# A change to a kernel

A Trainium2 kernel in raw Bass. Each change is traced through the code before it is run; then its result is given, and at the end why.

## The inputs

From the reference program:

~~~python
kernel_name = 'mk_vit_tower_cls_d4_tok_img768_r4_d547cc'
~~~

The reference program's inputs, by name, type and shape:

~~~text
x: float32 [8, 3, 128, 128]
cls_tok: float32 [1, 1, 192]
L0_tok_w_patch: float32 [768, 192]
L0_tok_b_patch: float32 [192]
L0_tok_g1: float32 [192]
L0_tok_beta1: float32 [192]
L0_tok_w_qkv: float32 [192, 2304]
L0_tok_w_out: float32 [768, 192]
L0_tok_b_out: float32 [192]
L0_tok_g2: float32 [192]
L0_tok_beta2: float32 [192]
L0_tok_w_ff1: float32 [192, 768]
L0_tok_b_ff1: float32 [768]
L0_tok_w_ff2: float32 [768, 192]
L0_tok_b_ff2: float32 [192]
L0_attn_Wq: float32 [192, 768]
L0_attn_Wk: float32 [192, 768]
L0_attn_Wv: float32 [192, 384]
L0_attn_Wg: float32 [192, 384]
L0_attn_Wo: float32 [384, 192]
L0_attn_gn_weight: float32 [384]
L0_attn_gn_bias: float32 [384]
L0_ffn_router_w: float32 [16, 192]
L0_ffn_w1: float32 [192, 3072]
L0_ffn_w2: float32 [3072, 192]
L1_attn_W_Q: float32 [12, 192, 64]
L1_attn_b_Q: float32 [12, 64]
L1_attn_W_K: float32 [12, 192, 64]
L1_attn_b_K: float32 [12, 64]
L1_attn_W_V: float32 [12, 192, 64]
L1_attn_b_V: float32 [12, 64]
L1_attn_W_O: float32 [12, 64, 192]
L1_attn_b_O: float32 [192]
L1_ffn_router_w: float32 [192, 8]
L1_ffn_w1: float32 [8, 192, 768]
L1_ffn_w2: float32 [8, 768, 192]
L2_attn_w_qkv: float32 [576, 192]
L2_attn_b_qkv: float32 [576]
L2_attn_w_proj: float32 [192, 192]
L2_attn_b_proj: float32 [192]
L2_ffn_fc1_w: float32 [768, 192]
L2_ffn_fc1_b: float32 [768]
L2_ffn_fc2_w: float32 [192, 768]
L2_ffn_fc2_b: float32 [192]
L2_ffn_gate_pair: float32 [6, 2, 192]
L2_ffn_atom_in_w: float32 [5, 768, 192]
L2_ffn_atom_in_b: float32 [5, 768]
L2_ffn_atom_out_w: float32 [5, 192, 768]
L2_ffn_atom_out_b: float32 [5, 192]
L2_ffn_balance_bias: float32 [6, 2]
L3_attn_w_q: float32 [8, 192, 96]
L3_attn_w_k: float32 [8, 192, 96]
L3_attn_w_v: float32 [8, 192, 96]
L3_attn_w_o: float32 [8, 96, 192]
L3_attn_rel_emb: float32 [8, 199, 96, 1]
L3_ffn_slots: float32 [64, 192]
L3_ffn_scale: float32 [64]
L3_ffn_fc1_weight: float32 [64, 192, 768]
L3_ffn_fc1_bias: float32 [64, 768]
L3_ffn_fc2_weight: float32 [64, 768, 192]
L3_ffn_fc2_bias: float32 [64, 192]
L3_ffn_norm_weight: float32 [192]
~~~

## The kernel

This version passes the check below. Parts that the changes do not touch are left out, as marked.

~~~python
from contextlib import ExitStack
import numpy as np
import concourse.bass as bass
from concourse import mybir
F32 = mybir.dt.float32
BF16 = mybir.dt.bfloat16
F32R = mybir.dt.float32r
I32 = mybir.dt.int32
ALU = mybir.AluOpType
ACT = mybir.ActivationFunctionType
AX = mybir.AxisListType
B = 8
PATCHES = 64
T = PATCHES + 1
N = B * T
HALF = N // 2
D = 192
KC, KP = 2, 96
MLP = 768
HC = MLP // 128
SLOTS = 64
EPS = 1e-5
WARM = 8
E0, E1, ATOMS, NCLS = 16, 8, 5, 6
WIDTHS0 = [128] * 8 + [256] * 8
NC_TOK = NCLS * B
# ... lines 27 to 35 left out
RESIDENT = dict(
    ones=128, ident=128, group_ones=128,
# ... lines 38 to 53 left out
    at, out = 0, {}
# ... lines 55 to 61 left out
        self.sem, self.base, self.total = sem, 0, 0
    def take(self, total):
        part = Signal(self.sem)
        part.base, part.total = self.base, total
        self.base += total
        return part
    def at(self, n):
        assert 1 <= n <= self.total, (n, self.total)
        return self.sem, self.base + n
class Order:
    def __init__(self, sem):
        self.sem, self.n = sem, 0
# ... lines 74 to 101 left out
def norm_stage(e, gamma=None, beta=None, split=True):
# ... lines 103 to 112 left out
    hi, lo = (t[:, :, :].rearrange("p k (u n) -> p k u n", u=2) for t in (e.xn_hi, e.xn_lo))
# ... lines 114 to 130 left out
    def vector(dve):
        def low_half(u):
            dve.wait_ge(*high.at(u + 1))
            dve.tensor_tensor(lo[:, :, u, :], xn[:, :, u, :], hi[:, :, u, :], ALU.subtract).then_inc(low.sem, 1)
# ... lines 135 to 155 left out
    def scalar(act):
# ... lines 157 to 164 left out
        for u in range(parts):
            act.wait_ge(*xn_ready.at(u + 1))
            act.activation(hi[:, :, u, :], xn[:, :, u, :], ACT.Copy).then_inc(high.sem, 1)
    e.add(tensor=tensor, vector=vector, scalar=scalar)
def project_stage(e, units, ready, first=None):
# ... lines 170 to 173 left out
    def tensor(pe):
        def product(i, u):
            rows, parts, _, _ = units[i]
# ... lines 177 to 194 left out
    def scalar(act):
        for i in range(0, n, 2):
            rows, _, dst, bias = units[i]
# ... lines 198 to 200 left out
    def vector(dve):
        for i in range(1, n, 2):
            rows, _, dst, bias = units[i]
            dve.wait_ge(*ps_ready.at(i + 1))
            src = e.ps[0:rows, 2 * (i % 4):2 * (i % 4) + 2, 0:HALF]
            if bias is None:
                dve.tensor_copy(halves(dst), src).then_inc(by_dve.sem, 1)
            else:
                dve.tensor_scalar(halves(dst), src, bias, None, ALU.add).then_inc(by_dve.sem, 1)
    e.add(tensor=tensor, scalar=scalar, vector=vector)
def split_weights(e, weights, ready):
    n = len(weights)
    high_ready, low_ready = e.sig["ffn_up_hi"].take(n), e.sig["ffn_up_lo"].take(n)
    before = e.h_ready
    def part(half, i):
        rows = weights[i].shape[2]
# ... lines 217 to 220 left out
    def high(act, i):
        act.activation(part(e.down_high, i), weights[i], ACT.Copy).then_inc(high_ready.sem, 1)
# ... lines 223 to 238 left out
    def products(pe, i, u, dst):
        wh, wl = part(e.down_high, i), part(e.down_low, i)
        for k in range(KC):
            xh, xl = e.xn_hi[:, k, u * HALF:(u + 1) * HALF], e.xn_lo[:, k, u * HALF:(u + 1) * HALF]
            for m, (w, x) in enumerate(((wh, xh), (wh, xl), (wl, xh))):
                last = pe.matmul(dst, w[:, k, :], x, start=(k == 0 and m == 0), stop=(k == KC - 1 and m == 2))
# ... lines 245 to 247 left out
    e.add(scalar=first_scalar)
    return v
def project_split_stage(e, v, units):
# ... lines 251 to 270 left out
    def scalar(act):
        for i in range(n):
            act.wait_ge(*ps_ready.at(i + 1))
            if i % 2 == 0:
                act.activation(halves(units[i][1]), banks(i), ACT.Copy).then_inc(by_act.sem, 1)
# ... lines 276 to 281 left out
    e.add(tensor=tensor, scalar=scalar, gpsimd=v.gpsimd, vector=vector)
def rotate_stage(e, v, units, perm, ready):
    n = len(units)
    split_ready = e.split_ready
    sig = lambda name: e.sig["rot_" + name].take(n)
    x_ps, x_sb, x_hi, x_lo = sig("ps"), sig("x"), e.sig["ffn_hid_hi"].take(n), e.sig["ffn_hid_lo"].take(n)
    swapped, cosed, sined, turned = sig("swapped"), sig("cosed"), sig("sined"), sig("turned")
    perm_ready = e.sig["rot_perm"].take(1)
    e.rotated = turned.at(n)
# ... lines 291 to 322 left out
    def scalar(act):
        for i in range(n):
# ... lines 325 to 332 left out
            act.activation(xh[:, i % 2, :], x[:, i % 2, :], ACT.Copy).then_inc(x_hi.sem, 1)
# ... lines 334 to 337 left out
    def cos_gpsimd(pool, i):
        pool.wait_ge(*x_sb.at(i + 1))
        if i >= 2:
            pool.wait_ge(*turned.at(i - 1))
# ... lines 342 to 345 left out
    def vector(dve):
# ... lines 347 to 352 left out
        for i in range(n):
# ... lines 354 to 356 left out
            if i >= 1:
                dve.wait_ge(*turned.at(i))
# ... lines 359 to 364 left out
            dve.tensor_tensor(units[i][3], xcos[:, i % 2, :], xsin[:, :], ALU.add).then_inc(turned.sem, 1)
    v.after_low = cos_gpsimd
    e.add(tensor=tensor, scalar=scalar, gpsimd=gpsimd, vector=vector)
def attention_stage(e, kind, wv, ready, q_of, k_of, heads, dv, scale, t0=0, b_v=None, causal=None, bias=None,
# ... lines 369 to 379 left out
    z_ready, p_ready = e.sig["att_z"].take(soft), e.sig["att_p"].take(soft)
# ... lines 381 to 383 left out
    if kind == "softmax":
        s_read = z_ready
# ... lines 386 to 399 left out
    def tensor(pe):
# ... lines 401 to 421 left out
        def turn(b):
# ... lines 423 to 425 left out
            for i in range(hh):
                for par in range(2):
                    last = pe.transpose(e.ps[0:tn, 4 + par, i * tn:(i + 1) * tn],
                                        z[0:tn, b % 2, par, i * tn:(i + 1) * tn], e.ident[0:tn, 0:tn])
            last.then_inc(pt_ps.sem, 1)
        def outputs(b):
# ... lines 432 to 435 left out
            for i in range(hh):
                for par in range(2):
                    h = 2 * i + par
                    rows = slice(64 * par, 64 * par + 64) if paired else slice(0, dv)
                    last = pe.matmul(e.ps[rows, 6 + par, i * tn:(i + 1) * tn], vb[0:tn, b % 2, h * dv:(h + 1) * dv],
# ... lines 441 to 451 left out
    def scalar(act):
        def values(b):
# ... lines 454 to 456 left out
            src = e.ps[0:tn, 2:2 + vg, 0:384]
            dst = vb[0:tn, b % 2, 0:vw].rearrange("p (g n) -> p g n", g=vg)
            act.activation(dst, src, ACT.Copy).then_inc(v_sb.sem, 1)
        def turned(b):
# ... lines 461 to 463 left out
            act.activation(pt[0:tn, b % 2, :, 0:hh * tn], e.ps[0:tn, 4:6, 0:hh * tn], ACT.Copy)\
               .then_inc(pt_sb.sem, 1)
        for i in range(B + lag):
            if i >= lag and not retention:
                turned(i - lag)
            if i < B:
                values(i)
                if not retention:
                    act.wait_ge(*z_ready.at(i + 1))
# ... lines 473 to 482 left out
    def vector(dve):
        def before(b):
            dve.wait_ge(*s_ps.at(b + 1))
            src = e.ps[0:tn, 0:2, 0:hh * tn]
            if retention:
                if b >= 2:
                    dve.wait_ge(*o_ps.at(b - 1))
                dve.tensor_tensor(pt[0:tn, b % 2, :, 0:hh * tn], src, mask, ALU.mult).then_inc(s_read.sem, 1)
# ... lines 491 to 493 left out
            if kind == "softmax":
                src4 = src.rearrange("p u (h n) -> p u h n", n=tn)
                e.dve_order.settle(dve, dve.tensor_reduce(e.mx[0:tn, :, 0:hh], src4, AX.X, ALU.max))
                dve.tensor_tensor(zv(b), src4, bc(e.mx[0:tn, :, 0:hh], b), ALU.subtract).then_inc(z_ready.sem, 1)
                return
            if kind == "causal":
                for par in range(2):
                    last = dve.scalar_tensor_tensor(
                        out=zv(b)[:, par], in0=src[:, par].rearrange("p (h n) -> p h n", n=tn),
# ... lines 503 to 509 left out
            else:
                for par in range(2):
                    last = dve.scalar_tensor_tensor(out=z[0:tn, b % 2, par, 0:hh * tn], in0=src[:, par],
# ... lines 513 to 516 left out
            dve.tensor_tensor(zv(b), zv(b), bc(e.mx[0:tn, :, 0:hh], b), ALU.subtract).then_inc(z_ready.sem, 1)
# ... lines 518 to 522 left out
        def outputs(b):
            dve.wait_ge(*o_ps.at(b + 1))
            for par in range(2):
                src = (e.ps[64 * par:64 * par + 64, 6 + par, 0:hh * tn] if paired
                       else e.ps[0:dv, 6 + par, 0:hh * tn]).rearrange("p (h n) -> p h n", n=tn)
                dst = (e.oT[64 * par:64 * par + 64, 0:hh, cols(b)] if paired
                       else e.oT[0:dv, par:2 * hh:2, cols(b)])
                if b_v is None:
                    last = dve.tensor_copy(dst, src)
                else:
                    own = b_v[64 * par:64 * par + 64, :].unsqueeze(2).to_broadcast([64, hh, tn])
                    last = dve.tensor_tensor(dst, src, own, ALU.add)
# ... lines 535 to 545 left out
    e.add(tensor=tensor, scalar=scalar, gpsimd=gpsimd, vector=vector)
# ... lines 547 to 557 left out
    e.add(tensor=tensor, vector=lambda dve: add_halves(e, dve, ps_ready, added, 4, bias))
    e.h_ready, e.h_half = [added.at(2)], [added.at(1)]
def ffn_stage(e, first, entries, func, bias=None, out_bias=None, expert_of=None, ready=(), add=None, beside=None):
    n = entries * HC
    sig = lambda name, count=n: e.sig["ffn_" + name].take(count)
    up_ps, acted, down, out = sig("up"), sig("act"), sig("down", n - 1), sig("out", 2)
# ... lines 564 to 567 left out
    for i in range(entries):
        e.up_used.append(up_ps.at(HC * (i + 1)))
        e.down_used.append(down.at(HC * (i + 1)) if i < entries - 1 else out.at(2))
    split_ready = e.split_ready
    def up_w(c):
        w = e.w_up[:, (first + c // HC) % RING, :].rearrange("p (k n) -> p k n", k=KC)
        return w[:, :, 128 * (c % HC):128 * (c % HC) + 128]
    def down_w(c):
        return e.w_down[:, (first + c // HC) % RING, D * (c % HC):D * (c % HC) + D]
# ... lines 577 to 582 left out
    def load(eng, loaded, c):
        if c % HC == 0:
            entry = first + c // HC
            eng.wait_ge(loaded[entry % RING], 16 * (entry // RING + 1))
    def tensor(pe):
# ... lines 588 to 595 left out
        def dn(c):
# ... lines 597 to 607 left out
            if c < n - 1:
                last.then_inc(down.sem, 1)
# ... lines 610 to 625 left out
    def scalar(act):
        def high_up(c):
# ... lines 628 to 630 left out
            act.activation(up_half(e.up_high, c), up_w(c), ACT.Copy).then_inc(up_hi.sem, 1)
        for c in range(min(3, n)):
            high_up(c)
        for c in range(n + 1):
            if c < n:
                act.wait_ge(*up_ps.at(c + 1))
                if c >= 4:
                    act.wait_ge(*down.at(c - 3))
                act.activation(halves(hid(c)), e.ps[:, 2 * (c % 2):2 * (c % 2) + 2, 0:HALF], func,
                               bias=0.0 if bias is None else bias[:, c:c + 1]).then_inc(acted.sem, 1)
            if c >= 1:
                act.wait_ge(*gated.at(c))
                act.activation(e.hid_high[:, (c - 1) % 4, :], hid(c - 1), ACT.Copy).then_inc(hid_hi.sem, 1)
# ... lines 644 to 656 left out
    def vector(dve):
        def high_down(c):
            load(dve, e.down_loaded, c)
            if c >= 4:
                dve.wait_ge(*down.at(c - 3))
# ... lines 662 to 681 left out
    e.add(tensor=tensor, scalar=scalar, gpsimd=gpsimd, vector=vector)
    e.h_ready, e.h_half = ([added.at(1)], None) if add else ([added.at(2)], [added.at(1)])
def router_stage(e, router, experts, topk):
    lg_ps, z_ready, p_ready = e.sig["rt_ps"].take(1), e.sig["att_z"].take(1), e.sig["att_p"].take(1)
    g_ready = e.sig["rt_g"].take(1)
    turned, hi_ready, lo_ready = e.sig["rt_turned"].take(1), e.sig["rt_hi"].take(1), e.sig["rt_lo"].take(1)
# ... lines 688 to 695 left out
    lg = e.ps[0:T, 0, 0:B * experts].rearrange("p (b x) -> p b x", b=B)
    def bc(ap):
        return ap.unsqueeze(2).to_broadcast([T, B, experts])
    def tensor(pe):
        pe.wait_ge(*xn_ready)
        for b in range(B):
            for k in range(KC):
                last = pe.matmul(lg[:, b, :], e.xn[:, k, b * T:(b + 1) * T],
# ... lines 704 to 706 left out
        for b in range(B):
            last = pe.matmul(e.ps[0:experts, 6 + b // 4, (b % 4) * T:(b % 4 + 1) * T], pv[:, b, :],
                             e.ident[0:T, 0:T], start=True, stop=True)
        last.then_inc(turned.sem, 1)
# ... lines 711 to 721 left out
    def scalar(act):
        act.wait_ge(*z_ready.at(1))
        act.activation(pv, pv, ACT.Exp).then_inc(p_ready.sem, 1)
        for x in range(0, experts, 2):
            act.wait_ge(*rep_ps.at(x + 1))
            act.activation(halves(e.gates[:, x, :]), e.ps[:, 2 * (x % 4):2 * (x % 4) + 2, 0:HALF], ACT.Copy)\
               .then_inc(by_act.sem, 1)
    def vector(dve):
        dve.wait_ge(*lg_ps.at(1))
        e.dve_order.settle(dve, dve.tensor_reduce(sm[:, :], lg, AX.X, ALU.max))
        dve.tensor_tensor(pv, lg, bc(sm[:, :]), ALU.subtract).then_inc(z_ready.sem, 1)
# ... lines 733 to 746 left out
        dve.wait_ge(*turned.at(1))
        src = e.ps[0:experts, 6:8, 0:HALF]
        dve.tensor_copy(halves(gt[0]), src).then_inc(hi_ready.sem, 1)
        dve.wait_ge(*hi_ready.at(1))
        dve.tensor_tensor(halves(gt[1]), src, halves(gt[0]), ALU.subtract)\
# ... lines 752 to 756 left out
    e.add(tensor=tensor, scalar=scalar, vector=vector)
def build(nc, a, scratch, out):
    e = Env()
    e.scratch = scratch
    with ExitStack() as ctx:
# ... lines 762 to 773 left out
        def field(name, rows=128):
            at, n = res_at[name]
            return res[0:rows, at:at + n]
        def packed(stage, name, rows=128):
            at, n = pack_at[stage][0][name]
            return pack_buf[("tok", "ret", "rope", "quant", "rel").index(stage) % 2][0:rows, at:at + n]
        e.field, e.packed = field, packed
        e.ones, e.ident = field("ones"), field("ident")
        w_up = sb("w_up", [128, RING, KC * MLP])
        e.w_up = w_up[0:KP, :, :]
        e.w_down = sb("w_down", [128, RING, HC * D])
# ... lines 785 to 793 left out
        big = [sb(n, [128, 8, N]) for n in ("q_or_gates", "k_or_gates")]
        e.hid_high, e.hid_low = over(("hid_high", [128, 4, N]), ("hid_low", [128, 4, N]))
        big.append(sb("o_or_patches", [128, 8, N]))
        e.qT, e.kT, e.oT = big
        e.big = big
# ... lines 799 to 801 left out
        def part_of(buf):
            def part(at, rows, shape):
# ... lines 804 to 807 left out
                return buf[0:rows, at:at + n].rearrange(f"p ({names}) -> p {names}",
# ... lines 809 to 831 left out
        e.ps = ctx.enter_context(nc.psum_tensor("ps", [128, 8, 512], F32))
# ... lines 833 to 838 left out
        e.sig = {n: Signal(sem(n)) for n in names}
# ... lines 840 to 849 left out
        def add(**k):
            for name, f in k.items():
                progs[name].append(f)
        e.add = add
        e.a = a
        e.nc = nc
        e.sem = sem
# ... lines 857 to 862 left out
        def first_vector(dve):
            e.dve_order.settle(dve, dve.memset(e.eps[:, :], EPS))
            dve.wait_ge(e.res_loaded, 16)
            dve.tensor_copy(e.one_hot[:, :], e.ident[0:E0, 0:E0])
# ... lines 867 to 870 left out
        add(scalar=first_scalar, vector=first_vector, tensor=first_tensor, gpsimd=first_gpsimd)
# ... lines 872 to 926 left out
    e.add(scalar=scalar)
def kc(ap, width):
    return lambda k, lo=0, hi=width: ap[:, k * width + lo:k * width + hi]
# ... lines 930 to 943 left out
def stage_tok_attn(e):
# ... lines 945 to 948 left out
    project_split_stage(e, v, [(128, dst[:, c, :]) for dst in (e.qT, e.kT) for c in range(6)])
# ... lines 950 to 959 left out
    def add(dve, added):
        for j in range(KC):
            last = dve.scalar_tensor_tensor(
                out=halves(e.h[:, j, :]), in0=e.ps[0:KP, 4 + 2 * j:6 + 2 * j, 0:HALF],
                scalar=e.field("tok_b_ff2")[0:KP, j:j + 1], in1=halves(e.h[:, j, :]), op0=ALU.add, op1=ALU.add)
        e.dve_order.settle(dve, last)
        hv = e.h[:, :, :].rearrange("p k (b t) -> p k b t", t=T)
        dve.tensor_copy(hv[:, :, :, 0], e.field("cls", KP).unsqueeze(2).to_broadcast([KP, KC, B]))\
           .then_inc(added.sem, 1)
    ffn_stage(e, ENTRY_TOK, 1, ACT.Gelu, e.field("tok_b_ff1"), add=add)
def stage_retention(e):
    pk = lambda n, rows=128: e.packed("ret", n, rows)
# ... lines 972 to 976 left out
    rotate_stage(e, v, [(None, pk("cos_" + n), pk("sin_" + n), dst[:, c, :])
                        for n, dst in (("q", e.qT), ("k", e.kT)) for c in range(6)], pk("perm"), [loaded])
# ... lines 979 to 1021 left out
    def scalar(act):
# ... lines 1023 to 1025 left out
        act.activation(mean[:, :], e.ps[:, 7, 0:G], ACT.Sqrt, bias=e.eps[:, :], scale=1.0 / (64 * T))\
# ... lines 1027 to 1030 left out
    e.add(tensor=tensor, scalar=scalar, vector=vector)
# ... lines 1032 to 1034 left out
def gates_view(e):
    class G:
        def __getitem__(self, key):
            p, x, t = key
            return e.big[x // 8][p, x % 8, t]
# ... lines 1040 to 1048 left out
def stage_rope_attn(e):
    pk = lambda n, rows=128: e.packed("rope", n, rows)
# ... lines 1051 to 1055 left out
    rotate_stage(e, v, [(e.field(bn)[:, c:c + 1], pk("cos"), pk("sin"), dst[:, c, :])
                        for bn, dst in (("b_q", e.qT), ("b_k", e.kT)) for c in range(6)], pk("perm"), [loaded])
# ... lines 1058 to 1063 left out
def rel_bias(e):
    summed = e.sig["rb_sum"].take(1)
# ... lines 1066 to 1077 left out
def stage_moe1(e):
# ... lines 1079 to 1090 left out
    ffn_stage(e, ENTRY_MOE1, E1, ACT.Gelu, expert_of=lambda c: c // HC, ready=e.gated, beside=beside)
    e.add(scalar=bias_write)
# ... lines 1093 to 1095 left out
def quant_weights(e):
# ... lines 1097 to 1099 left out
    at = [e.pack_at["quant"][1]]
    def ints(rows, n):
        lo = at[0]
        at[0] += n // 2
        return spare[0:rows, lo:lo + n // 2].bitcast(BF16)
# ... lines 1105 to 1113 left out
    def step(dve, n):
        if n == 0:
            dve.wait_ge(e.pack_loaded[1], 32)
            dve.tensor_copy(v.ident16, e.ident)
# ... lines 1118 to 1120 left out
        do = lambda ins: e.dve_order.settle(dve, ins)
        do(dve.tensor_reduce(scale, w, AX.X, ALU.max, apply_absolute_value=True))
        do(dve.tensor_scalar(scale, scale, 1.0 / QMAX, EPS_Q, ALU.mult, ALU.max))
        do(dve.reciprocal(inverse, scale))
        do(dve.tensor_scalar(w, w, inverse, ROUND, ALU.mult, ALU.add))
        last = dve.tensor_scalar(w_int, w, ROUND, QMAX, ALU.subtract, ALU.min)
# ... lines 1127 to 1130 left out
def stage_quant(e):
# ... lines 1132 to 1134 left out
    x_int = e.big[0][0:KP, 6, :].bitcast(BF16)
    qkv16 = e.big[1][:, 3:8, :].rearrange("p c n -> p (c n)").bitcast(BF16)[:, 0:9 * N]\
        .rearrange("p (c n) -> p c n", c=9)
    ctx16 = qkv16[:, 0:PADC, :]
    raw = lambda c: (e.big[0][:, c, :] if c < 6 else e.big[1][:, c - 6, :])
    ctx = e.big[2][:, 0:PADC, :]
# ... lines 1141 to 1169 left out
    def w_scalar(act):
        act.wait_ge(*wT_ps.at(1))
        for b in range(3):
            n = min(1024, 2 * 9 * 128 - 1024 * b)
            act.activation(wT[:, 1024 * b:1024 * b + n], ps16(4 + b)[0:KP, 0:n], ACT.Copy)
        act.wait_ge(*wT_ps.at(2))
        act.activation(wpT, ps16(7)[:, 0:PADC * D], ACT.Copy).then_inc(wT_sb.sem, 1)
    norm_stage(e, split=False)
    x_ready = e.xn_ready
    e.add(tensor=w_tensor, scalar=w_scalar)
    e.add(scalar=e.bias_read)
# ... lines 1181 to 1201 left out
    e.add(vector=x_vector, gpsimd=peak_gpsimd(1))
# ... lines 1203 to 1261 left out
    e.add(tensor=proj_tensor, scalar=proj_scalar)
    e.add(vector=r_vector, scalar=r_scalar, gpsimd=peak_gpsimd(2))
# ... lines 1264 to 1266 left out
    spare_rows = e.big[0][0:T, 0:3, :].rearrange("p c n -> p (c n)")
# ... lines 1268 to 1318 left out
    def scalar(act):
        def values(b):
# ... lines 1321 to 1323 left out
            act.activation(v16[:, 384 * (b % 2):384 * (b % 2) + 384], ps16(4)[0:T, 0:384], ACT.Copy)\
# ... lines 1325 to 1328 left out
        for b in range(B):
# ... lines 1330 to 1332 left out
            act.activation(e16, bufs(b)[2], ACT.Copy).then_inc(sg["e16"].sem, 1)
# ... lines 1334 to 1336 left out
            act.activation(eT.rearrange("p (i n) -> p i n", i=12),
                           ps16(5)[0:T, 0:792].rearrange("p (i n) -> p i n", i=12)[:, :, 0:T], ACT.Copy)\
               .then_inc(sg["eT_sb"].sem, 1)
            act.wait_ge(*sg["o_ps"].at(b + 1))
            act.activation(ctx[:, :, b * T:b * T + T], e.ps[:, 6, 0:PADC * T].rearrange("p (c n) -> p c n", c=PADC),
                           ACT.Copy).then_inc(sg["o_sb"].sem, 1)
# ... lines 1343 to 1411 left out
    e.add(tensor=tensor, scalar=scalar, gpsimd=gpsimd, vector=vector)
# ... lines 1413 to 1443 left out
    e.add(vector=c_vector, gpsimd=peak_gpsimd(3), tensor=c_tensor)
    e.h_ready, e.h_half = [added.at(1)], None
    e.pack_b_free = e.h_ready
def stage_routes(e):
    norm_stage(e)
    x_ready = e.xn_ready
    R = 2
    part = e.part_of(e.big[1][:, :, :].rearrange("p c n -> p (c n)"))
    do = lambda dve, ins: e.dve_order.settle(dve, ins)
    cl = part(1600, KP, [KC, NCLS, B])
    prod = part(1700, KP, [KC, R, NCLS, B])
    c2 = part(1900, KP, [KC, NC_TOK])
    gw = e.field("gate_pair", KP).rearrange("p (k r n) -> p k r n", k=KC, r=R)
    gw2 = part(2000, KP, [KC, R * NCLS])
    lens = part(2030, 128, [NC_TOK + R * NCLS])
    lg = part(2100, 128, [R, NCLS, B])
    m = part(2200, 128, [NCLS, B])
    gate = part(2300, 128, [R, NCLS, B])
    H = [part(2400 + 288 * r, 128, [HC, NCLS, B]) for r in range(R)]
    pre = [part(3000 + 288 * i, 128, [HC, NCLS, B]) for i in range(2)]
    res = [part(3600 + 96 * r, KP, [KC, NCLS, B]) for r in range(R)]
    hv = e.h[:, :, :].rearrange("p k (b t) -> p k t b", t=T)
    xv = e.xn[:, :, :].rearrange("p k (b t) -> p k t b", t=T)
    sq_ready, dots, lens_ready = e.sig["g_sq"].take(1), e.sig["g_dots"].take(1), e.sig["g_lens"].take(1)
    z_ready, p_ready = e.sig["att_z"].take(1), e.sig["att_p"].take(1)
    def g_tensor(pe):
# ... lines 1470 to 1481 stand in the diff
        dve.wait_ge(*x_ready)
        do(dve, dve.tensor_copy(cl, xv[:, :, 0:NCLS, :]))
        for k in range(KC):
            dve.tensor_tensor(prod[:, k], cl[:, k].unsqueeze(1).to_broadcast([KP, R, NCLS, B]),
                              gw[:, k].unsqueeze(3).to_broadcast([KP, R, NCLS, B]), ALU.mult)
# ... lines 1487 to 1499 stand in the diff
        both = lambda ap: ap.unsqueeze(1).to_broadcast([128, R, NCLS, B])
        dve.tensor_tensor(lg, lg, both(m), ALU.subtract).then_inc(z_ready.sem, 1)
        dve.wait_ge(*p_ready.at(1))
        do(dve, dve.tensor_tensor(m, lg[:, 0], lg[:, 1], ALU.add))
        do(dve, dve.reciprocal(m, m))
        do(dve, dve.tensor_tensor(lg, lg, both(m), ALU.mult))
# ... lines 1506 to 1512 stand in the diff
                hp = e.h[:, j, u * HALF:(u + 1) * HALF].rearrange("p (b t) -> p b t", t=T)[:, :, NCLS:]
                last = dve.scalar_tensor_tensor(
                    out=hp, in0=e.ps[0:KP, 4 + 2 * j + u, 0:HALF].rearrange("p (b t) -> p b t", t=T)[:, :, NCLS:],
# ... lines 1516 to 1525 stand in the diff
        for a in range(ATOMS):
            entry = ENTRY_ATOM + a
            pe.wait_ge(e.up_loaded[entry % RING], 16 * (entry // RING + 1))
            if a >= 2:
                pe.wait_ge(*pre_ready.at(a - 1))
            w = e.w_up[:, entry % RING, :].rearrange("p (k n) -> p k n", k=KC)
            for c in range(HC):
                for k in range(KC):
                    last = pe.matmul(e.ps[:, a % 2, NC_TOK * c:NC_TOK * c + NC_TOK], w[:, k, 128 * c:128 * c + 128],
                                     cl[:, k].rearrange("p n b -> p (n b)"), start=(k == 0), stop=(k == KC - 1))
            last.then_inc(up.sem, 1)
        pe.wait_ge(*acted.at(ATOMS))
        for a in range(ATOMS):
            entry = ENTRY_ATOM + a
# ... lines 1540 to 1557 stand in the diff
            dve.wait_ge(*up.at(a + 1))
            if a >= 2:
                dve.wait_ge(*acted.at(a - 1))
            dve.tensor_tensor(pre[a % 2].rearrange("p c n b -> p c (n b)"),
# ... lines 1562 to 1568 stand in the diff
                                      ob[:, r].unsqueeze(3).to_broadcast([KP, KC, NCLS, B]), ALU.add))
            do(dve, dve.tensor_tensor(res[r], res[r], gate[0:KP, r].unsqueeze(1).to_broadcast([KP, KC, NCLS, B]),
                                      ALU.mult))
        do(dve, dve.tensor_tensor(res[0], res[0], res[1], ALU.add))
        dve.tensor_tensor(hv[:, :, 0:NCLS, :], hv[:, :, 0:NCLS, :], res[0], ALU.add).then_inc(added.sem, 1)
    e.add(tensor=tensor, scalar=scalar, vector=vector)
    e.h_ready, e.h_half = [added.at(1)], None
def stage_rel_attn(e):
    bias = e.zf[0:T, :, 0:4 * T]
    flipped, bias_sb = e.sig["rb_flip"].take(1), e.sig["rb_sb"].take(1)
    h_before = e.h_ready
    def b_vector(dve):
        dve.wait_ge(*flipped.at(1))
        for u in range(2):
            for par in range(2):
                last = dve.tensor_copy(bias[:, par, 2 * u * T:2 * u * T + 2 * T].rearrange("p (h n) -> p h n", n=T),
                                       e.ps[0:T, 4 + u, 0:HALF].rearrange("p (h n) -> p h n", n=T)[:, par:4:2, :])
# ... lines 1586 to 1595 left out
    e.add(vector=b_vector, tensor=b_tensor)
# ... lines 1597 to 1600 left out
    project_split_stage(e, v, [(96, dst[0:96, h, :]) for dst in (e.qT, e.kT) for h in range(8)])
# ... lines 1602 to 1607 left out
def stage_slots(e):
    norm_stage(e, split=False)
    do = lambda dve, ins: e.dve_order.settle(dve, ins)
    S = SLOTS
    xr, tok = e.big[0][0:KP, 0:2, :], e.big[0][0:KP, 2:4, :]
    ytop, ybot = e.big[0][:, 4, 0:S * B], e.big[0][:, 5, 0:S * B // 2]
    y2 = e.big[0][0:KP, 6:8, 0:S * B].rearrange("p k (s b) -> p k s b", b=B)
    disp = e.big[1][0:S, 0, :].rearrange("p (b t) -> p b t", b=B)
    comb = e.big[1][0:T, 1, 0:S * B].rearrange("p (b s) -> p b s", b=B)
    dispT = e.big[1][0:T, 2, 0:S * B].rearrange("p (b s) -> p b s", b=B)
    combT = e.big[1][0:S, 3, :].rearrange("p (b t) -> p b t", b=B)
    xrow = e.big[1][0:T, 4:7, :].rearrange("p c n -> p (c n)")[:, 0:B * D]
    yrow = e.big[2][0:S, 0:3, :].rearrange("p c n -> p (c n)")[:, 0:B * D]
    rms = e.big[1][0:KP, 7, :]
# ... lines 1622 to 1624 left out
    names = "sl2 sln slr slt_ps slt_sb ms_sq ms_ps ms_std xr l_sq l_ps l_n tok rows lg_ps w t_ps t_sb y_ps y_sb".split()
# ... lines 1626 to 1628 left out
    def ones_sum(pe, src, bank):
        for u in range(2):
            for k in range(KC):
                last = pe.matmul(e.ps[0:KP, bank + u, 0:HALF], e.ones[0:KP, 0:KP], halves(src[:, k, :])[:, u, :],
                                 start=(k == 0), stop=(k == KC - 1))
        return last
    def tensor(pe):
        pe.wait_ge(*s["slr"].at(1))
        for k in range(KC):
            last = pe.transpose(e.ps[0:KP, 7, k * S:k * S + S], sl[:, k * KP:(k + 1) * KP], e.ident[0:S, 0:S])
# ... lines 1639 to 1655 left out
        for b in range(B):
            for k in range(KC):
                last = pe.transpose(e.ps[0:T, 4 + b // 2, (b % 2) * D + k * KP:(b % 2) * D + k * KP + KP],
                                    xr[:, k, b * T:b * T + T], e.ident[0:KP, 0:KP])
        last.then_inc(s["rows"].sem, 1)
        pe.wait_ge(*s["w"].at(1))
        for b in range(B):
            pe.transpose(e.ps[0:T, 3, b * S:b * S + S], disp[:, b, :], e.ident[0:S, 0:S])
        for b in range(B):
            last = pe.transpose(e.ps[0:S, b // 4, (b % 4) * T:(b % 4) * T + T], comb[:, b, :], e.ident[0:T, 0:T])
        last.then_inc(s["t_ps"].sem, 1)
        pe.wait_ge(*s["t_sb"].at(1))
        for lo, m in ((0, 128), (128, 64)):
            for b in range(B):
                last = pe.matmul(e.ps[0:m, 4 + lo // 128, b * S:b * S + S], xrow[:, b * D + lo:b * D + lo + m],
                                 dispT[:, b, :], start=True, stop=True)
        last.then_inc(s["y_ps"].sem, 1)
    def scalar(act):
        act.wait_ge(*s["sl2"].at(1))
        act.activation(sn[:, 1:2], sn[:, 0:1], ACT.Sqrt).then_inc(s["sln"].sem, 1)
# ... lines 1676 to 1681 left out
        act.activation(halves(e.std[:, :]), e.ps[0:KP, 2:4, 0:HALF], ACT.Sqrt).then_inc(s["l_n"].sem, 1)
        act.wait_ge(*s["ms_ps"].at(1))
        act.activation(halves(rms), e.ps[0:KP, 0:2, 0:HALF], ACT.Sqrt, bias=e.eps[0:KP, :], scale=1.0 / D)\
# ... lines 1685 to 1688 left out
    def vector(dve):
        slots = e.field("slots", S)
        do(dve, dve.tensor_tensor(sl2[:, :], slots, slots, ALU.mult))
        dve.tensor_reduce(sn[:, 0:1], sl2[:, :], AX.X, ALU.add).then_inc(s["sl2"].sem, 1)
        dve.wait_ge(*s["sln"].at(1))
        do(dve, dve.tensor_scalar(sn[:, 1:2], sn[:, 1:2], 1e-5, None, ALU.max))
        do(dve, dve.reciprocal(sn[:, 1:2], sn[:, 1:2]))
# ... lines 1696 to 1702 left out
        do(dve, dve.scalar_tensor_tensor(out=e.std[:, :], in0=rms, scalar=1e-5, in1=e.std[:, :], op0=ALU.mult,
                                         op1=ALU.max))
        do(dve, dve.reciprocal(e.std[:, :], e.std[:, :]))
        for dst, scale, ready in ((tok, e.std[:, :], "tok"), (xr, rms, "xr")):
            if ready == "xr":
                do(dve, dve.reciprocal(rms, rms))
            for k in range(KC):
                last = dve.scalar_tensor_tensor(out=dst[:, k, :], in0=e.xn[:, k, :],
# ... lines 1711 to 1717 left out
        do(dve, dve.tensor_reduce(md.rearrange("p (u b) -> p u b", u=2), lgd, AX.X, ALU.max))
        do(dve, dve.tensor_reduce(mc, lgc, AX.X, ALU.max))
# ... lines 1720 to 1723 left out
        dve.wait_ge(*s["rows"].at(1))
        dve.tensor_copy(xrow.rearrange("p (q n) -> p q n", q=4), e.ps[0:T, 4:8, 0:2 * D])
        dve.wait_ge(*s["p"].at(1))
        do(dve, dve.tensor_reduce(sd, disp, AX.X, ALU.add))
        do(dve, dve.tensor_reduce(sc, comb, AX.X, ALU.add))
        do(dve, dve.reciprocal(sd, sd))
        do(dve, dve.reciprocal(sc, sc))
# ... lines 1731 to 1741 left out
    e.add(tensor=tensor, scalar=scalar, vector=vector)
# ... lines 1743 to 1745 left out
    sig = {n: e.sig["sl_" + n] for n in "stat up h turn1 pre act down y turn2 out".split()}
    place = e.slot_places
    b1 = e.field("slot_b1").rearrange("p (c s) -> p c s", c=HC)
    b2 = e.field("slot_b2", KP).rearrange("p (k s) -> p k s", k=KC)
    stat = e.part(600, 128, [2, 6, GR])
    gel = e.part(1000, 128, [2, GS, HC, GR])
    preb = e.part(2600, 128, [2, HC * GR])
# ... lines 1753 to 1763 left out
    def slot_gpsimd(pool):
# ... lines 1765 to 1770 left out
        def body(i, final):
            for v in range(2):
# ... lines 1773 to 1777 left out
                for half in range(2):
                    rows = slice(64 * half, 64 * half + 64)
                    pool.wait_ge(sig["stat"].sem, 3 * g + half + 1)
                    pool.tensor_copy(strided(f[rows], GS * GR + half * B, [48, 2], [1, B]),
                                     ybot[rows, bass.ds(g * 2 * B, 2 * B)].rearrange("p (u b) -> p u b", b=B))\
# ... lines 1783 to 1785 left out
    def slot_tensor(pe):
# ... lines 1787 to 1798 left out
        def turn1(i, v):
# ... lines 1800 to 1802 left out
            for c in range(HC):
                last = pe.matmul(e.ps[:, 4, GR * c:GR * c + GR], hrow[:, v, 128 * c:128 * c + 128],
                                 e.ident[0:GR, 0:GR], start=True, stop=True)
            last.then_inc(sig["turn1"].sem, 1)
        def dn(i, v):
# ... lines 1808 to 1810 left out
            for p in range(2):
                pe.wait_ge(e.slot_loaded[4 * v + 2 + p], 16 * (i + 1))
                w = place[4 * v + 2 + p].rearrange("p (u c n) -> p u c n", u=2, c=HC)
                for u in range(2):
                    for c in range(HC):
                        last = pe.matmul(e.ps[0:GR, 5 + v, 0:D], gel[:, v, 2 * p + u, c, :], w[:, u, c, :],
                                         start=(p == 0 and u == 0 and c == 0), stop=(p == 1 and u == 1 and c == HC - 1))
                last.then_inc(sig["down"].sem, 1)
        def turn2(i, v):
# ... lines 1820 to 1822 left out
            for k in range(KC):
                last = pe.matmul(e.ps[0:KP, 7, GR * k:GR * k + GR], yo[:, v, KP * k:KP * k + KP],
                                 e.ident[0:GR, 0:GR], start=True, stop=True)
# ... lines 1826 to 1844 left out
    def slot_scalar(act):
        def body(i, final):
            for v in range(2):
# ... lines 1848 to 1850 left out
                act.activation(hrow[:, v].rearrange("p (n m) -> p n m", n=2), e.ps[0:GR, 2 * v:2 * v + 2, 0:384],
                               ACT.Copy).then_inc(sig["h"].sem, 1)
                act.wait_ge(sig["pre"].sem, g + 1)
                since(act, sig["down"], 2 * g - 2)
                out = strided(gel[:, v].rearrange("p u c r -> p (u c r)"), 0, [GR, HC], [HC * GR + B, GS], [1, B])
                act.activation(out, preb[:, v].rearrange("p (c u b) -> p c u b", c=HC, u=GS), ACT.Gelu)\
# ... lines 1857 to 1859 left out
    def slot_vector(dve):
        def out(i, v):
# ... lines 1862 to 1864 left out
            dve.tensor_tensor(e.big[0][0:KP, 6:8, bass.ds(g * GR, GR)].rearrange("p k (u b) -> p k u b", b=B),
                              e.ps[0:KP, 7, 0:KC * GR].rearrange("p (k u b) -> p k u b", k=KC, b=B), bias, ALU.add)\
               .then_inc(sig["out"].sem, 1)
        def body(i, final):
            for v in range(2):
# ... lines 1870 to 1872 left out
                bias = b1[:, :, bass.ds(g * GS, GS)].unsqueeze(3).to_broadcast([128, HC, GS, B])
                dve.tensor_tensor(preb[:, v].rearrange("p (c u b) -> p c u b", c=HC, u=GS),
                                  e.ps[:, 4, 0:HC * GR].rearrange("p (c u b) -> p c u b", c=HC, u=GS), bias, ALU.add)\
# ... lines 1876 to 1880 left out
                dve.wait_ge(sig["down"].sem, 2 * g + 2)
# ... lines 1882 to 1885 left out
    def slot_sync(sp):
# ... lines 1887 to 1898 left out
        with sp.Fori(0, GROUPS // 2 - 1) as i:
            for v in range(2):
                for p in range(4):
                    n = 4 * v + p
                    sp.wait_ge(sig["up" if p < 2 else "down"].sem, 2 * (2 * i + v) + p % 2 + 1)
                    sp.dma_start(place[n], e.a["slot_w"][8 * (i + 1) + n]).then_inc(e.slot_loaded[n], 16)
    e.add(gpsimd=slot_gpsimd, tensor=slot_tensor, scalar=slot_scalar, vector=slot_vector, sync=slot_sync)
    turned, rows_sb = e.sig["so_yr_ps"].take(1), e.sig["so_yr_sb"].take(1)
    out_ps, added = e.sig["out_ps"].take(1), e.sig["h_ready"].take(1)
    def o_tensor(pe):
        pe.wait_ge(e.sig["sl_out"].sem, GROUPS)
        for b in range(B):
            for k in range(KC):
                last = pe.transpose(e.ps[0:S, b // 2, (b % 2) * D + k * KP:(b % 2) * D + k * KP + KP],
                                    y2[:, k, :, b], e.ident[0:KP, 0:KP])
        last.then_inc(turned.sem, 1)
        pe.wait_ge(*rows_sb.at(1))
        for j in range(KC):
            for b in range(B):
                last = pe.matmul(e.ps[0:KP, 4 + 2 * j + b // 4, (b % 4) * T:(b % 4) * T + T],
                                 yrow[:, b * D + j * KP:b * D + j * KP + KP], combT[:, b, :], start=True, stop=True)
        last.then_inc(out_ps.sem, 1)
    def o_vector(dve):
        dve.wait_ge(*turned.at(1))
        dve.tensor_copy(yrow.rearrange("p (q n) -> p q n", q=4), e.ps[0:S, 0:4, 0:2 * D]).then_inc(rows_sb.sem, 1)
        dve.wait_ge(*out_ps.at(1))
        for j in range(KC):
            last = dve.tensor_tensor(halves(e.h[:, j, :]), e.ps[0:KP, 4 + 2 * j:6 + 2 * j, 0:HALF],
                                     halves(e.h[:, j, :]), ALU.add)
        last.then_inc(added.sem, 1)
    e.add(tensor=o_tensor, vector=o_vector)
    e.h_ready, e.h_half = [added.at(1)], None
# ... lines 1931 to 1937 stand in the diff
ALL_STAGES = [stage_embed, stage_tok_attn, stage_tok_ffn, stage_retention, stage_moe0, stage_rope_attn, stage_moe1,
              stage_quant, stage_routes, stage_rel_attn, stage_slots]
def pack_fields(fields, values):
    at, n = offsets(fields)
    out = np.zeros((128, n), np.float32)
    for name, v in values.items():
        lo, width = at[name]
        v = v.reshape(v.shape[0], -1)
        assert v.shape[1] == width, (name, v.shape, width)
        out[0:v.shape[0], lo:lo + width] = v
    assert set(values) == set(fields), set(fields) ^ set(values)
    return out
def constant_tables():
    f = np.float32
    pos = np.arange(T, dtype=f)
    half = 64
    inv = f(1.0) / f(10000.0) ** (np.arange(half, dtype=f) / f(half))
# ... lines 1955 to 1975 left out
    c["group_ones"] = np.kron(np.eye(2, dtype=f), np.ones((64, 64), f))
    return c
def host_layout(i):
    i = {k: np.asarray(v) for k, v in i.items()}
    c = constant_tables()
    def rows(w, p=KP):
# ... lines 1982 to 1992 left out
    dst = np.array([[r, l] for l in (0, 1, 2) for r in (3, 4)])
# ... lines 1994 to 1996 left out
    a["resident"] = pack_fields(RESIDENT, dict(
        ones=np.ones((128, 128)), ident=np.eye(128), group_ones=c["group_ones"],
# ... lines 1999 to 2003 left out
        router0=rows(i["L0_ffn_router_w"].T), b_q=col(i["L1_attn_b_Q"][:, rope].reshape(-1), 128),
        b_k=col(i["L1_attn_b_K"][:, rope].reshape(-1), 128), b_o=col(i["L1_attn_b_O"], KP),
        router1=rows(i["L1_ffn_router_w"]), b_qkv=col(padded_b.reshape(-1), 128),
# ... lines 2007 to 2009 left out
        atom_in_b=i["L2_ffn_atom_in_b"].reshape(ATOMS, HC, 128).transpose(2, 0, 1),
        atom_out_b=i["L2_ffn_atom_out_b"][dst].reshape(NCLS, 2, KC, KP).transpose(3, 1, 2, 0),
        norm_w=col(i["L3_ffn_norm_weight"], KP), slots=i["L3_ffn_slots"], slot_scale=i["L3_ffn_scale"][:, None],
        slot_b1=i["L3_ffn_fc1_bias"].reshape(SLOTS, HC, 128).transpose(2, 1, 0),
        slot_b2=i["L3_ffn_fc2_bias"].reshape(SLOTS, KC, KP).transpose(2, 1, 0)))
    wqkv = i["L0_tok_w_qkv"]
    a["pack_tok"] = pack_fields(PACKS["tok"], dict(
        w_patch=rows(i["L0_tok_w_patch"], 128), wq=rows(wqkv[:, 0:768]), wk=rows(wqkv[:, 768:1536]),
        wv=rows(wqkv[:, 1536:]), wo=rows(i["L0_tok_w_out"], 128)))
    a["pack_ret"] = pack_fields(PACKS["ret"], dict(
        wq=rows(i["L0_attn_Wq"]), wk=rows(i["L0_attn_Wk"]), wv=rows(i["L0_attn_Wv"]), wg=rows(i["L0_attn_Wg"]),
        wo=rows(i["L0_attn_Wo"], 128), cos_q=c["cos_q"], sin_q=c["sin_q"], cos_k=c["cos_k"], sin_k=c["sin_k"],
        mask=c["mask"], perm=c["swap64"]))
    a["pack_rope"] = pack_fields(PACKS["rope"], dict(
        wq=rows(heads(i["L1_attn_W_Q"][:, :, rope])), wk=rows(heads(i["L1_attn_W_K"][:, :, rope])),
        wv=rows(heads(i["L1_attn_W_V"])), wo=rows(i["L1_attn_W_O"].reshape(768, D), 128),
        b_v=col(i["L1_attn_b_V"].reshape(-1), 128), cos=c["cos"], sin=c["sin"],
        causal=c["causal"], perm=c["swap32"]))
    a["pack_quant"] = pack_fields(PACKS["quant"], dict(
        w_qkv=rows(padded.reshape(9 * 128, D), 128), w_proj=rows(padded_p.reshape(D, 384))))
    a["pack_rel"] = pack_fields(PACKS["rel"], dict(
        wq=rows(heads(i["L3_attn_w_q"])), wk=rows(heads(i["L3_attn_w_k"])), wv=rows(heads(i["L3_attn_w_v"])),
# ... lines 2032 to 2035 left out
    a["patches"] = np.ascontiguousarray(rows(full.reshape(768, N), 128))
# ... lines 2037 to 2040 left out
    a["ffn_up"] = np.stack([rows(w).reshape(KP, KC * MLP) for w in ups])
    a["ffn_down"] = np.stack([rows(w, 128).reshape(128, HC * D) for w in downs])
# ... lines 2043 to 2045 left out
    down = i["L3_ffn_fc2_weight"].reshape(SLOTS // 2, 2, HC, 128, D).transpose(0, 3, 1, 2, 4)
    a["slot_w"] = np.stack([up.reshape(-1, 2, 128, UNIT), down.reshape(-1, 2, 128, UNIT)], axis=1)\
# ... lines 2048 to 2061 left out
~~~

## The check

Each version is built for the chip and then run in the instruction-level simulator with its race detector on. The run must end, and the outputs must be finite and agree with the reference within bounds. A version can fail by a data race, a semaphore race, a deadlock, NaN or inf, wrong values, a read of memory that it has not written, or a refusal by the build. The simulator fills memory that was never written with NaN and refuses most reads of bytes that still belong to an earlier tile. The race detector takes semaphore waits and drains, with what follows from them, as order. Queue order serves between TensorE's matmuls and transposes, except in the row-tile case below; on another engine it does not order a compute instruction's write after an earlier compute instruction's read, whatever the distance. It also counts as data races, when nothing orders them, two engines on one PSUM bank and 32-partition quadrant, reads included; two matmuls from different row tiles of one tiling mode into one bank and quadrant; and two Pool instructions in which different Q7 cores both read or both write the same 16 partitions, the cores being counted from each operand's start partition. A wait on an engine's compute instruction covers its earlier compute instructions. Most reads of SBUF or PSUM bytes last written under another tensor's name are refused, padding included.

## Change 1, to the kernel above

~~~diff
--- before.py
+++ after.py
@@ -1470,12 +1470,11 @@
         pe.wait_ge(*sq_ready.at(1))
         for src, lo, n in ((prod.rearrange("p k r n b -> p k (r n b)"), 0, 96), (c2, 96, 48), (gw2, 144, 12)):
             for k in range(KC):
-                last = pe.matmul(e.ps[:, 0, lo:lo + n], e.ones[0:KP, :], src[:, k, :], start=(k == 0), stop=(k == KC - 1))
+                last = pe.matmul(e.ps[:, 2, lo:lo + n], e.ones[0:KP, :], src[:, k, :], start=(k == 0), stop=(k == KC - 1))
         last.then_inc(dots.sem, 1)
-        pe.wait_ge(*z_ready.at(1))
     def g_scalar(act):
         act.wait_ge(*dots.at(1))
-        act.activation(lens, e.ps[:, 0, 96:156], ACT.Sqrt).then_inc(lens_ready.sem, 1)
+        act.activation(lens, e.ps[:, 2, 96:156], ACT.Sqrt).then_inc(lens_ready.sem, 1)
         act.wait_ge(*z_ready.at(1))
         act.activation(lg, lg, ACT.Exp).then_inc(p_ready.sem, 1)
     def g_vector(dve):
@@ -1487,13 +1486,14 @@
         dve.tensor_tensor(gw2, gw.rearrange("p k r n -> p k (r n)"), gw.rearrange("p k r n -> p k (r n)"), ALU.mult)
         clf = cl.rearrange("p k n b -> p k (n b)")
         dve.tensor_tensor(c2, clf, clf, ALU.mult).then_inc(sq_ready.sem, 1)
+    def gate_vector(dve):
         dve.wait_ge(*lens_ready.at(1))
         do(dve, dve.tensor_scalar(lens, lens, 1e-12, None, ALU.max))
         do(dve, dve.reciprocal(lens, lens))
         cn = lens[:, 0:NC_TOK].rearrange("p (n b) -> p n b", b=B).unsqueeze(1).to_broadcast([128, R, NCLS, B])
         wn = lens[:, NC_TOK:].rearrange("p (r n) -> p r n", r=R).unsqueeze(3).to_broadcast([128, R, NCLS, B])
         bal = e.field("balance").rearrange("p (r n) -> p r n", r=R).unsqueeze(3).to_broadcast([128, R, NCLS, B])
-        do(dve, dve.tensor_tensor(lg, e.ps[:, 0, 0:96].rearrange("p (r n b) -> p r n b", r=R, b=B), cn, ALU.mult))
+        do(dve, dve.tensor_tensor(lg, e.ps[:, 2, 0:96].rearrange("p (r n b) -> p r n b", r=R, b=B), cn, ALU.mult))
         do(dve, dve.tensor_tensor(lg, lg, wn, ALU.mult))
         do(dve, dve.tensor_tensor(lg, lg, bal, ALU.add))
         do(dve, dve.tensor_tensor(m, lg[:, 0], lg[:, 1], ALU.max))
@@ -1506,7 +1506,7 @@
         do(dve, dve.tensor_tensor(gate[:, 0], lg[:, 0], lg[:, 1], ALU.is_ge))
         do(dve, dve.tensor_scalar(gate[:, 1], gate[:, 0], -1.0, 1.0, ALU.mult, ALU.add))
         do(dve, dve.tensor_tensor(gate, gate, lg, ALU.mult))
-    e.add(tensor=g_tensor, scalar=g_scalar, vector=g_vector)
+    e.add(vector=g_vector)
     def add_patches(dve, added):
         for j in range(KC):
             for u in range(2):
@@ -1516,10 +1516,13 @@
                     scalar=e.field("fc2_b", KP)[:, j:j + 1], in1=hp, op0=ALU.add, op1=ALU.add)
         last.then_inc(added.sem, 1)
     ffn_stage(e, ENTRY_FC, 1, ACT.Gelu, e.field("fc1_b"), add=add_patches)
+    e.add(tensor=g_tensor, scalar=g_scalar, vector=gate_vector)
     up, pre_ready, acted = e.sig["a_up"].take(ATOMS), e.sig["a_pre"].take(ATOMS), e.sig["a_act"].take(ATOMS)
     down, added = e.sig["a_down"].take(ATOMS), e.sig["h_ready"].take(1)
     e.up_used += [up.at(a + 1) for a in range(ATOMS)]
     e.down_used += [down.at(a + 1) for a in range(ATOMS)]
+    rows_sb, turned = e.sig["a_rows"].take(ATOMS), e.sig["a_turned"].take(1)
+    rows = e.big[0][0:NC_TOK, 0:2, :].rearrange("p c n -> p (c n)")
     def classes(a):
         return slice(2 * a, 2 * a + 2) if a < 3 else slice(a - 3, NCLS, 2)
     def tensor(pe):
@@ -1540,18 +1543,29 @@
             pe.wait_ge(e.down_loaded[entry % RING], 16 * (entry // RING + 1))
             w = e.w_down[:, entry % RING, :].rearrange("p (c n) -> p c n", c=HC)
             route = 1 if a < 3 else 0
+            for c in range(HC):
+                last = pe.matmul(e.ps[0:NC_TOK, (4 + a) % 8, 0:D],
+                                 H[route][:, c].rearrange("p n b -> p (n b)"), w[:, c, :], start=(c == 0), stop=(c == HC - 1))
+            last.then_inc(down.sem, 1)
+        own = e.ident[0:NC_TOK, 0:NC_TOK].rearrange("p (n b) -> p n b", b=B)
+        for a in range(ATOMS):
+            route = 1 if a < 3 else 0
+            pe.wait_ge(*rows_sb.at(a + 1))
             for j in range(KC):
                 dst = e.ps[0:KP, 2 + route, NC_TOK * j:NC_TOK * j + NC_TOK].rearrange("p (n b) -> p n b", b=B)
-                for c in range(HC):
-                    last = pe.matmul(dst[:, classes(a), :], w[:, c, KP * j:KP * j + KP], H[route][:, c, classes(a), :],
-                                     start=(c == 0), stop=(c == HC - 1))
-            last.then_inc(down.sem, 1)
+                last = pe.matmul(dst[:, classes(a), :], rows[:, a * D + KP * j:a * D + KP * j + KP],
+                                 own[:, classes(a), :], start=True, stop=True)
+        last.then_inc(turned.sem, 1)
     def scalar(act):
         for a in range(ATOMS):
             act.wait_ge(*pre_ready.at(a + 1))
             route = 0 if a < 3 else 1
             act.activation(H[route][:, :, classes(a), :], pre[a % 2][:, :, classes(a), :], ACT.Gelu)\
                .then_inc(acted.sem, 1)
+        for a in range(ATOMS):
+            act.wait_ge(*down.at(a + 1))
+            act.activation(rows[:, a * D:a * D + D], e.ps[0:NC_TOK, (4 + a) % 8, 0:D],
+                           ACT.Copy).then_inc(rows_sb.sem, 1)
     def vector(dve):
         bias = e.field("atom_in_b").rearrange("p (a c) -> p a c", a=ATOMS)
         for a in range(ATOMS):
@@ -1562,7 +1576,7 @@
                               e.ps[:, a % 2, 0:HC * NC_TOK].rearrange("p (c n) -> p c n", c=HC),
                               bias[:, a].unsqueeze(2).to_broadcast([128, HC, NC_TOK]), ALU.add)\
                .then_inc(pre_ready.sem, 1)
-        dve.wait_ge(*down.at(ATOMS))
+        dve.wait_ge(*turned.at(1))
         ob = e.field("atom_out_b", KP).rearrange("p (r k n) -> p r k n", r=R, k=KC)
         for r in range(R):
             do(dve, dve.tensor_tensor(res[r], e.ps[0:KP, 2 + r, 0:KC * NC_TOK].rearrange("p (k n b) -> p k n b", k=KC, b=B),
@@ -1931,7 +1945,7 @@
 EXTRA_SIGNALS = """gn_sums gn_ps gn_sq gn_silu gn_cent gn_std gn_done
     q_wint q_wt_ps q_wt_sb q_peak q_peaked q_xint q_bint q_ratio q_biased q_q16 q_c16
     q_s_ps q_x q_half q_f2 q_t q_q q_pw q_e q_e16 q_eT_ps q_eT_sb q_v_ps q_v_sb q_o_ps q_o_sb
-    g_sq g_dots g_lens a_up a_pre a_act a_down rb_sum rb_flip rb_sb
+    g_sq g_dots g_lens a_up a_pre a_act a_down a_rows a_turned rb_sum rb_flip rb_sb
     so_sl2 so_sln so_slr so_slt_ps so_slt_sb so_ms_sq so_ms_ps so_ms_std so_xr so_l_sq so_l_ps so_l_n so_tok so_rows
     so_lg_ps so_w so_t_ps so_t_sb so_y_ps so_y_sb so_yr_ps so_yr_sb
     sl_stat sl_up sl_h sl_turn1 sl_pre sl_act sl_down sl_y sl_turn2 sl_out""".split()
~~~

### Trace

1. Hunks in order.
- Hunk 1: dots and lengths move from PSUM bank 0 to bank 2, columns 0:156. `pe.wait_ge(*z_ready.at(1))` is dropped.
- Hunk 2: the vector program is split into `g_vector` and `gate_vector`. The latter reads bank 2.
- Hunk 3: only `g_vector` is added before the FFN.
- Hunk 4: `g_tensor`, `g_scalar` and `gate_vector` are added after the FFN. New signals `a_rows` (5) and `a_turned` (1) appear, with `rows` in big[0], 48 partitions, chunks 0:2.
- Hunk 5: down products become token-major [48,192] in banks (4+a)%8. ACT copies them to `rows`. PE turns them through the identity into banks 2 and 3.
- Hunk 6: DVE waits on `turned` instead of `down`.
- Hunk 7: two signal names are registered.

2. Program order per engine after the change.
- PE: FFN, dots, five ups, five downs, ten turns.
- ACT: FFN, lens Sqrt, Exp, five Gelus, five copies.
- DVE: norm, `g_vector`, FFN with `add_patches`, `gate_vector`, five pre adds, result.

Can these block each other? `dots` needs only `sq_ready`, incremented by c2 in `g_vector`, ahead of the FFN on DVE. `lens_ready` needs `dots`, z needs `lens_ready`, and p needs z. PE meanwhile goes on to the ups, and from a=2 waits for `pre_ready.at(a - 1)`, which DVE gives after the gate. No edge points back, so this part completes.

3. Bank 2 before the dots: the FFN has HC = 6, so c=5 uses banks 2 and 3, read by ACT into `hid(5)`. Can the dots matmul overwrite bank 2 under that read? ACT makes `hid_high` for c=5 only after the activation and the wait `gated.at(6)`. The exact waits of `dn` are left out, but dn(5) consumes that split, so PE has passed ACT's read when it reaches `g_tensor`. The same chain covers bank 0 (c=4) before the atom up for a=0.

4. Bank 2 after the dots, given the dropped z wait. The ups go to `e.ps[:, a % 2, ...]`, banks 0,1,0,1,0. Downs go to 4,5,6,7,0. Bank 2 is next written by turns with route 0, a=3 and 4; a<3 writes bank 3. Before any turn PE passes `acted.at(ATOMS)`. That needs `pre_ready` 5, which DVE increments after its bank 2 read in the gate. ACT's Sqrt read precedes `lens_ready`, which DVE awaited. The removed wait guarded FFN writes to bank 0, and these no longer follow the dots. ACT and DVE do not meet in bank 2 either, since DVE's read follows `lens_ready`.

5. Do prod, c2, gw2 and cl survive the FFN? They occupy columns 1600 to 2024 of big[1]. In the old order cl (1600) and gate (2300 to 2396) already lived across the same FFN. The first MoE stage also keeps expert gates in all of big[0] and big[1] through `gates_view` while its FFN runs. The location of `hid` is left out, but an FFN that writes there would spoil those gates. `prod` takes 2·2·48 = 192 columns, 1700 to 1892; c2 96 from 1900; gw2 24 from 2000; lens 60 from 2030; lg 96 from 2100. None overlaps another.

6. Is `sq_ready` enough for prod and gw2? c2 carries the increment and is the last of the DVE group. A wait on a compute instruction covers that engine's earlier compute instructions, so all three sources are complete.

7. Down products by hand.
- a=0: route 1, stationary `H[1][:, c]` flattened to [128,48], moving `w[:, c, :]` [128,192]. Output is [48,192], bank 4, start at c=0 and stop at c=5.
- a=2: bank 6.
- a=4: route 0, bank 0.

Is all of H written? Gelus a=0,1,2 write H[0] classes 0:2, 2:4, 4:6. a=3 writes H[1] classes 0,2,4 and a=4 writes 1,3,5. PE waits for all five, so both are full and nothing unwritten is read.

Banks 4 to 7 were last read by `add_patches` on DVE, ahead of the pre adds, hence before acted 5. Bank 0 was last read by the pre add for a=4, likewise before acted 5. Each down group has a bank to itself while open, so one group's start flag cannot clear another's partial sum, the hazard the Trainium skill's PSUM page describes.

8. ACT copies: `act.wait_ge(*down.at(a + 1))`, a=0 reads bank 4 at value 1, a=4 reads bank 0 at value 5. PE may then be writing bank 5, 6, 7 or 0, or turning into 2 and 3. While ACT reads bank (4+a)%8, no later PE instruction of this stage writes that bank. DVE is parked on `turned`. No bank meets two engines at once.

9. `rows`: 2·520 = 1040 columns, last use 4·192+192 = 960. It is written by ACT under big[0]'s own name and read by PE after `rows_sb.at(a + 1)`, columns a·192+96j to +96, exactly those just written. Earlier quant accesses to big[0] precede the h update on which the norm of this stage depends. Some of their lines are left out. The next user is rel attention's projection of qT, which follows a norm on `added`. `added` follows `turned`.

10. Turn arithmetic: stationary [48,96], moving `own[:, classes(a), :]`, which is [48,2,8] or [48,3,8], output [96,16] or [96,24]. The identity columns select tokens n·8+b, so dst gets the product of atom a for its own classes, the same values the removed loop placed there. Bank 3 gets classes 0:2, 2:4, 4:6; bank 2 gets 0,2,4 and 1,3,5, for j=0 in columns 0:48 and j=1 in 48:96. Every column DVE reads is filled.

Each is a complete one-matmul group. A later start clears bits but not data, per the Trainium skill's PSUM page, so earlier columns keep their sums. Operands are SBUF fp32 from partition 0, and all turns use one row tile.

11. Could the row count 48 after K=96 dots in bank 2 conflict across row tiles? Semaphores separate them (step 4), and both start at row 0. Closed.

12. Signals: `last.then_inc(turned.sem, 1)` fires once, after the ten turns. DVE's `turned.at(1)` therefore covers banks 2 and 3. `down` still counts one per atom, so `down_used` holds its meaning: weights are read fully before the increment, and no down waits on ACT's copies. The change adds two semaphores; the full name list is left out, though the visible extra list totals 77.

13. Next stage's early work: `b_tensor` writes banks 4 and 5. PE reaches it after `rows_sb.at(5)`, so ACT's reads there have ended.

14. Weighing: no fault was met. The riskiest access is the turn into bank 2 over the dots without the old z wait, closed by `pe.wait_ge(*acted.at(ATOMS))`. Second is `rows` in big[0], closed by `pe.wait_ge(*rows_sb.at(a + 1))`. The remaining doubt lies in the unprinted FFN and quant lines. The forecast is a pass.

Verdict before the run: it passes the check (chance of passing: 88 in 100).

### Result

The version passed the check.

## Why change 1 passed

A near version failed with a data race:

~~~text
PsumBankConflict: PSUM bank conflict (core 0): Activation READ(ps) and the earlier PE WRITE(ps) both use PSUM bank 4, partitions 0-31, and nothing orders them: the earlier instruction is PE instruction #4128 and engine Activation is only synchronized with PE instructions through #4122.
Prior Instruction I-5117 :  PE Matmult out=[dt.float32@ps_set+2240:[[4096, 48], [1, 192]]] in=[dt.float32@w_down_set+4416:[[4608, 128], [1, 192]], dt.float32@k_or_gates_set+2928:[[4160, 128], [1, 48]]] start_tensor_calc=False stop_tensor_calc=True tile_size=(128, 64) tile_position=(0, 0)  update:S[a_down]++1
[cut]
~~~

From that version to this one:

~~~diff
--- before.py
+++ after.py
@@ -1545,5 +1545,5 @@
             route = 1 if a < 3 else 0
             for c in range(HC):
-                last = pe.matmul(e.ps[0:NC_TOK, 4 + a // 2, D * (a % 2):D * (a % 2) + D],
+                last = pe.matmul(e.ps[0:NC_TOK, (4 + a) % 8, 0:D],
                                  H[route][:, c].rearrange("p n b -> p (n b)"), w[:, c, :], start=(c == 0), stop=(c == HC - 1))
             last.then_inc(down.sem, 1)
@@ -1565,5 +1565,5 @@
         for a in range(ATOMS):
             act.wait_ge(*down.at(a + 1))
-            act.activation(rows[:, a * D:a * D + D], e.ps[0:NC_TOK, 4 + a // 2, D * (a % 2):D * (a % 2) + D],
+            act.activation(rows[:, a * D:a * D + D], e.ps[0:NC_TOK, (4 + a) % 8, 0:D],
                            ACT.Copy).then_inc(rows_sb.sem, 1)
     def vector(dve):
~~~

The place most likely to break is the PE-to-ACT handover of the atom products. PE issues all five down groups back to back, and ACT copies group a as soon as `act.wait_ge(*down.at(a + 1))` passes, while PE may already be on group a+1. The line that keeps this right is `e.ps[0:NC_TOK, (4 + a) % 8, 0:D]`: groups 0 to 4 get banks 4, 5, 6, 7 and 0, one each, and the later turns go to banks 2 and 3 only.

The near version used `4 + a // 2`, so atoms 0 and 1 shared bank 4. Its message names a PE write at offset 2240 = 2048 + 192, which is bank 4, columns from 192: atom 1. ACT was synchronized through #4122 against #4128, six instructions earlier, one group of HC = 6. The read is therefore likely atom 0's copy. Disjoint columns did not help.

The rule, that two engines on one PSUM bank and 32-partition quadrant must be ordered, comes from the check and the message. The Trainium skill's PSUM page states the same hazard for the chip. Bank 0 is reused safely: PE waits `acted.at(ATOMS)`, which follows DVE's last pre add.

The trace in hindsight. The forecast was right. Step 8 decided it: it runs ACT's copies against PE's later writes and finds each bank free of later down groups. Step 14 ranks the turn into bank 2 as riskiest, while the near run shows that the down banks were the tighter spot; step 8 had closed that.

Steps 3, 5, 9 and 13 rest partly on left-out lines: the waits of `dn`, the place of `hid`, the quant accesses to big[0] and `b_tensor`. The pass settles in the simulator that these ranges and orders held there. A chip run of this version: not run.

To carry over. When one engine issues several matmul groups ahead of another engine's per-group copies, check that each group still to be written waits for the copy or has a PSUM bank or 32-partition quadrant other than the one being copied; disjoint columns of one bank and quadrant are not enough.
